# A change to a kernel

A Trainium2 kernel in raw Bass for eight cores. Each change is traced through the code before it is run; then its result is given, and at the end why.

## The inputs

From the reference program:

~~~python
kernel_name = 'mk_xattn_seq_d2_seqx_r4_d8e294'
~~~

The reference program's inputs, by name, type and shape, before any split over the cores:

~~~text
x: float32 [8, 256, 512]
ctx_2048: float32 [8, 256, 512]
L0_xattn_Wq: float32 [32, 256]
L0_xattn_bq: float32 [32]
L0_xattn_Wk: float32 [32, 256]
L0_xattn_bk: float32 [32]
L0_xattn_Wv: float32 [256, 256]
L0_xattn_bv: float32 [256]
L1_xattn_ln1_w: float32 [512]
L1_xattn_ln1_b: float32 [512]
L1_xattn_ln2_w: float32 [512]
L1_xattn_ln2_b: float32 [512]
L1_xattn_maa_x: float32 [512]
L1_xattn_maa_w1: float32 [512, 160]
L1_xattn_maa_w2: float32 [5, 32, 512]
L1_xattn_maa_stack: float32 [1, 5, 512]
L1_xattn_time_decay: float32 [512]
L1_xattn_td_w1: float32 [512, 64]
L1_xattn_td_w2: float32 [64, 512]
L1_xattn_u: float32 [32, 16, 1]
L1_xattn_Wr: float32 [512, 512]
L1_xattn_Wk: float32 [512, 512]
L1_xattn_Wv: float32 [512, 512]
L1_xattn_Wg: float32 [512, 512]
L1_xattn_Wo: float32 [512, 512]
L1_xattn_gn_w: float32 [512]
L1_xattn_gn_b: float32 [512]
L1_xattn_ffn_maa_k: float32 [512]
L1_xattn_ffn_maa_r: float32 [512]
L1_xattn_Wfk: float32 [512, 512]
L1_xattn_Wfr: float32 [512, 512]
L1_xattn_Wfv: float32 [512, 512]
~~~

## The kernel

This version passes the check below. Parts that the changes do not touch are left out, as marked.

~~~python
from contextlib import ExitStack
import concourse.bass as bass
from concourse import mybir
ALU = mybir.AluOpType
ACT = mybir.ActivationFunctionType
AX_X = mybir.AxisListType.X
F32 = mybir.dt.float32
NCORES = 8
P = 128
TOK, E = 256, 512
NH = 2
T = TOK // NH
NT = E // P
DQ = 32
H, D = 32, 16
SL = E // P
G = D // SL
DM, DD = 32, 64
NMIX = 5
MIX_K, MIX_W, MIX_V, MIX_R, MIX_G = range(NMIX)
ROW = TOK + 1
HROW = T + 1
HT = T // 2
T1 = HT + 1
DVE_KV = 2
SROWS = 4
PAIR = 2
GP = 2
CROWS = GP * SL
NCH = SL * G // GP
NS = 6
EPS = 1e-5
LAST_COLS = 160
FILL = 128
VECS = ["ln1_w", "ln1_b", "maa_x", "time_decay", "u", "gn_w", "gn_b", "ln2_w", "ln2_b", "ffn_k", "ffn_r"]
IDENT0 = 0
BV0 = IDENT0 + P
VEC0 = BV0 + NH
MAA0 = VEC0 + len(VECS) * SL
CONST_W = MAA0 + NMIX * SL
HEADS_W = H + 2 * P
STATE_W = SL * D + 2 * SL
FRONT_BANKS = {(0, "xnT"): 0, (0, "w1"): 1, (0, "m2"): 2, (0, "m1"): 6, (0, "m0"): 0, (0, "m3"): 5, (0, "v0"): 1, (0, "v1"): 3, (0, "v2"): 4, (0, "v3"): 7,
               (0, "td1"): 2, (0, "spread0"): 1, (0, "td2"): 2, (0, "k0"): 6, (0, "spread1"): 3, (1, "xnT"): 0, (0, "spread2"): 4, (0, "spread3"): 6,
               (0, "k"): 1, (0, "w1b"): 6, (1, "w1"): 0, (0, "m4"): 6, (1, "m2"): 2, (1, "m0"): 0, (0, "r"): 7, (1, "v"): 4,
               (1, "m1"): 2, (1, "m3"): 0, (1, "k"): 3, (1, "td1"): 2, (1, "td2"): 0, (0, "g"): 6, (1, "r"): 2, (1, "m4"): 0, (1, "g"): 0, (0, "fk"): 0}
FRONT = list(FRONT_BANKS)
AT = {use: i for i, use in enumerate(FRONT)}
FILLS = {"load": 8, "shift": 4, "h": 2, "mix": 7}
_INS = ["wqk", "bqk", "ctx", "x", "wv", "consts", "heads", "state", "maa_w1", "maa_w2", "td_w1", "td_w2",
        "Wv", "Wk", "Wr", "Wg", "Wo", "Wfk", "Wfr", "Wfv"]
def xattn_rwkv_kernel(nc, io, out_dram):
    with ExitStack() as ctx:
        def sb(name, *shape):
            return ctx.enter_context(nc.sbuf_tensor(name, list(shape), F32))
        def sem(name):
            return ctx.enter_context(nc.semaphore(name))
        states = sb("states", P, NS, CROWS, T)
        pairs = sb("pairs", P, NCH, CROWS, T1)
        wqk = states[:, 0:1, :, :].rearrange("p b r t -> p (b r t)")[:, 0:NH * 2 * P].rearrange("p (c d) -> p c d", d=2 * P)
        bqk = sb("bqk", P, 2)
        wv = sb("wv", P, NH, TOK)
        consts = sb("consts", P, CONST_W)
        heads = sb("heads", P, HEADS_W)
        state_in = sb("state_in", P, STATE_W)
        maa_w1 = sb("maa_w1", P, SL, NMIX * DM)
# ... lines 67 to 75 left out
        maa_stack = consts[:, MAA0:MAA0 + NMIX * SL].rearrange("p (f s) -> p f s", s=SL)
# ... lines 77 to 79 left out
        eps_col = sb("eps_col", P, 1)
        half_neg = sb("half_neg", P, 1)
# ... lines 82 to 92 left out
        ln_stat, ln_mv, ln_var, ln_rstd = sb("ln_stat", P, NH, 6), sb("ln_mv", P, NH, 2), sb("ln_var", P, NH), sb("ln_rstd", P, NH)
        xa, sx = sb("xa", P, SL, ROW), sb("sx", P, SL, TOK)
# ... lines 95 to 121 left out
        bank = [ctx.enter_context(nc.psum_tensor(f"bank{i}", [P, 512], F32)) for i in range(8)]
# ... lines 123 to 128 left out
        FV_COLS = (slice(0, E - LAST_COLS), slice(E - LAST_COLS, E))
        q_bank, k_bank, out_bank, value_bank = bank[0], bank[1], (bank[4], bank[5]), (bank[6], bank[7])
        score_bank, attnT_bank = bank[2:6], bank[0:4]
        def slots(ps):
            return ps[:, :].rearrange("p (s t) -> p s t", t=T)
        def toks(h):
            return slice(h * T, (h + 1) * T)
        def halves(x):
            return x.rearrange("p s (m e) -> p s m e", e=2)
        def firsts(x):
            return halves(x)[:, :, :, 0]
        def seconds(x):
            return halves(x)[:, :, :, 1]
        w_qk, ctx_landed, w_bqk, w_v0, w_const, w_heads, w_state, w_mix = (sem(n) for n in [
            "w_qk", "ctx_landed", "w_bqk", "w_v0", "w_const", "w_heads", "w_state", "w_mix"])
        x_landed = [sem(f"x{c}_landed") for c in range(NH)]
        w_landed = {n: sem(f"{n}_landed") for n in ["Wv", "Wk", "Wr", "Wg", "Wo", "Wfk", "Wfr", "Wfv"]}
        spread_ready = sem("spread_ready")
        vrep_landed = [sem(f"vrep{gp}_landed") for gp in range(G // GP)]
        out_stored = sem("out_stored")
        consts_set = sem("consts_set")
        q_filled, k_filled, q_ready, k_ready_a, v0_filled, vT_ready = sem("q_filled"), sem("k_filled"), sem("q_ready"), sem("k_ready_a"), sem("v0_filled"), sem("vT_ready")
        scores_filled, max_ready, exp_ready, sum_inv_ready = sem("scores_filled"), sem("max_ready"), sem("exp_ready"), sem("sum_inv_ready")
        attn_ready, attnT_filled = sem("attn_ready"), sem("attnT_filled")
        attnT_ready = [sem(f"attnT{n}_ready") for n in range(NT)]
        attn_filled, x_mid_ready = sem("attn_filled"), sem("x_mid_ready")
        front_filled = sem("front_filled")
        stat_ready, mv_ready, lvar_ready, lrstd_ready, xn_ready = (sem(n) for n in ["stat_ready", "mv_ready", "lvar_ready", "lrstd_ready", "xn_ready"])
        xa_prev_ready = sem("xa_prev_ready")
        xa_ready, sx_ready, sx1_ready, sx1_scaled, xx1_ready = (sem(n) for n in ["xa_ready", "sx_ready", "sx1_ready", "sx1_scaled", "xx1_ready"])
        xx_ready, ha_ready, hb_ready = sem("xx_ready"), sem("ha_ready"), [sem(f"hb{h}_ready") for h in range(NH)]
        mixed = [sem(f"mixed{f}") for f in range(NMIX)]
        xm_ready = [sem(f"xm{f}_ready") for f in range(NMIX)]
        slot_mixed, xv_ready = sem("slot_mixed"), sem("xv_ready")
        tw_ready, rate_ready, decay_ready, first_decay_ready = sem("tw_ready"), sem("rate_ready"), sem("decay_ready"), sem("first_decay_ready")
        w_ready, pair_decay_ready, pair_decay0_ready = sem("w_ready"), sem("pair_decay_ready"), sem("pair_decay0_ready")
        k_ready, v_ready, k_second_ready = sem("k_ready"), sem("v_ready"), sem("k_second_ready")
        k_first0_ready, k_first_ready = sem("k_first0_ready"), sem("k_first_ready")
        gate_ready, gate_w_ready = sem("gate_ready"), sem("gate_w_ready")
        pool_kv_ready, added, pool_added = sem("pool_kv_ready"), sem("added"), sem("pool_added")
# ... lines 169 to 187 left out
        DRAINED = {"xnT": (xa_ready, SL), "w1": (ha_ready, 1), "w1b": (hb_ready[0], 1), "k0": (k_second_ready, 1), "r": (prod_ready, NCH),
# ... lines 189 to 191 left out
        KEYS_READY = (2, 3)
        def drained(h, use):
            if use == "k":
                return k_second_ready, KEYS_READY[h]
            if use == "v":
                return v_ready, SL + 1
            if h == 0 and use in ("v0", "v1", "v2", "v3"):
                return v_ready, int(use[1]) + 1
            if use == "m2":
                return (xm_ready[MIX_V], 1) if h > 0 else (slot_mixed, SL)
            if use == "w1" and h > 0:
                return hb_ready[1], 1
            s, per = DRAINED[use]
            return s, (h + 1) * per
        def front_bank(h, use):
            return bank[FRONT_BANKS[h, use]]
        def filled(h, use):
            return AT[h, use] + 1
        def buf(h, c):
            return (h * NCH + c) % NS
        def products_of(h, c):
            return states[:, c, :, :] if h * NCH + c < DVE_KV else products_now
        def decay_rows(n):
            return decay_bank[n % 2][:, 0:SROWS * T1].rearrange("p (a t) -> p a t", t=T1)
        def kv_operands(h, c):
            s, gp = divmod(c, G // GP)
            v_rows = vrep[:, gp * GP:(gp + 1) * GP, :, toks(h)].rearrange("p g s t -> p (g s) t")
            k_row = k_mod[:, s, toks(h)].unsqueeze(1).to_broadcast([P, CROWS, T])
            return products_of(h, c)[:, :, :], v_rows, k_row
        def add_operands(h, c):
            two = halves(products_of(h, c)[:, :, :])
            return pairs[:, c, :, 1:T1], two[:, :, :, 0], two[:, :, :, 1]
        block = ctx.enter_context(nc.Block())
        @block.sync
        def _(sp):
            def load(dst, src, s):
                sp.dma_start(dst, src).then_inc(s, 16)
            load(wqk, io["wqk"], w_qk)
            load(ctx_in[:], io["ctx"].rearrange("(c p) n -> p c n", p=P), ctx_landed)
            for c in range(NH):
                load(x_in[:, c, :], io["x"][c * P:(c + 1) * P, :], x_landed[c])
            load(bqk[:], io["bqk"], w_bqk)
            load(wv[:], io["wv"], w_v0)
            load(consts[:], io["consts"], w_const)
            load(state_in[:], io["state"], w_state)
            load(maa_w1[:], io["maa_w1"], w_mix)
            load(maa_w2a[:], io["maa_w2"][0:P, :, :], w_mix)
            load(maa_w2b, io["maa_w2"][P:P + DM, :, :], w_mix)
            load(td_w1[:], io["td_w1"], w_mix)
            load(td_w2, io["td_w2"], w_mix)
            for n in ["Wv", "Wk", "Wr"]:
                load(w_proj[n][:], io[n], w_landed[n])
            load(heads[:], io["heads"], w_heads)
            load(w_proj["Wg"][:], io["Wg"], w_landed["Wg"])
            load(w_tok["Wo"][:], io["Wo"], w_landed["Wo"])
            load(w_proj["Wfk"][:], io["Wfk"], w_landed["Wfk"])
            for n in ["Wfr", "Wfv"]:
                load(w_tok[n][:], io[n], w_landed[n])
            sp.wait_ge(v_ready, SL + 1)
            for g in range(G):
                for to in range(G):
                    sp.dma_start(vrep[H * to:H * (to + 1), g, :, toks(1)], v_sb[H * g:H * (g + 1), :, toks(1)]).then_inc(vrep_landed[g // GP], 16)
            for h in range(NH):
                for c, cols in enumerate(FV_COLS):
                    sp.wait_ge(out_ready, h * len(FV_COLS) + c + 1)
                    sp.dma_start(out_dram[toks(h), cols], x_res[:, h, cols]).then_inc(out_stored, 16)
            sp.wait_ge(out_stored, 16 * NH * len(FV_COLS))
        W_MIX = 16 * 5
        CONSTS_SET = 4
        @block.tensor
        def _(pe):
            mm = nc.tensor.matmul
            def fill(n, idle=fill_bank):
                for _ in range(n):
                    mm(idle[:, 0:FILL], ones[:, 0:P], ones[:, :], start=True, stop=True)
            def attention_values(m):
                pe.wait_ge(w_v0, 16)
                for c in range(NH):
                    last = mm(value_bank[m // 2][:, (m % 2) * TOK:(m % 2 + 1) * TOK], ctx_in[:, c, m * P:(m + 1) * P], wv[:, c, :], start=(c == 0), stop=(c == NH - 1))
                last.then_inc(v0_filled, 1)
            def attention_scores():
                pe.wait_ge(w_qk, 16)
                pe.wait_ge(ctx_landed, 16)
                for c in range(NH):
                    last = mm(k_bank[:, :], wqk[:, c, P:2 * P], ctx_in[:, c, :], start=(c == 0), stop=(c == NH - 1))
                last.then_inc(k_filled, 1)
                for c in range(NH):
                    pe.wait_ge(x_landed[c], 16)
                    last = mm(q_bank[:, :], wqk[:, c, 0:P], x_in[:, c, :], start=(c == 0), stop=(c == NH - 1))
                last.then_inc(q_filled, 1)
                attention_values(0)
                pe.wait_ge(q_ready, 1)
                pe.wait_ge(k_ready_a, 1)
                for n in range(NT):
                    rows = slice(n * DQ, (n + 1) * DQ)
                    mm(score_bank[n][:, :], q_rep[rows, n * P:(n + 1) * P], k_rep[rows, :], start=True, stop=True).then_inc(scores_filled, 1)
                for m in range(1, NT):
                    attention_values(m)
# ... lines 290 to 306 left out
            def attention_out_wide(h):
                for m in range(NT):
                    last = mm(out_bank[h][:, :], vT[:, m, toks(h)], exp_T[:, :, m * P:(m + 1) * P], start=(m == 0), stop=(m == NT - 1))
                last.then_inc(attn_filled, 1)
            def claim(h, use):
                ps = FRONT_BANKS[h, use]
                before = [u for u in FRONT[:AT[h, use]] if FRONT_BANKS[u] == ps]
                if before:
                    pe.wait_ge(*drained(*before[-1]))
                return bank[ps]
            def front_xnT(h):
                pe.wait_ge(xn_ready, h + 1)
                ps = slots(claim(h, "xnT"))
                for s in range(SL):
                    last = nc.tensor.transpose(ps[:, s, :], xn[:, h, s * P:(s + 1) * P], ident)
                last.then_inc(front_filled, 1)
            def front_w1_first():
                pe.wait_ge(w_mix, W_MIX)
                ps = claim(0, "w1")
                for s in range(SL):
                    pe.wait_ge(xx_ready, s + 1)
                    last = mm(ps[:, 0:T], maa_w1[:, s, 0:P], xx[:, s, :], start=(s == 0), stop=(s == SL - 1))
                last.then_inc(front_filled, 1)
            def front_w1_gate():
                ps = claim(0, "w1b")
                for s in range(SL):
                    last = mm(ps[DD:DD + DM, 0:T], maa_w1[:, s, P:NMIX * DM], xx[:, s, :], start=(s == 0), stop=(s == SL - 1))
                last.then_inc(front_filled, 1)
            def front_w1(h):
# ... lines 336 to 340 left out
                for s in range(SL):
                    last = mm(ps[DD:DD + DM, T:2 * T], maa_w1[:, s, P:NMIX * DM], xx1[:, s, :], start=(s == 0), stop=(s == SL - 1))
                last.then_inc(front_filled, 1)
            def mix(h, *group):
                if MIX_G in group:
                    pe.wait_ge(hb_ready[h], 1)
                else:
                    pe.wait_ge(ha_ready, h + 1)
                if h > 0:
                    pe.wait_ge(hb_ready[1], 1)
                ps = [slots(claim(h, f"m{f}")) for f in group]
                for s in range(SL):
                    for f, of in zip(group, ps):
                        lo = f * DM % P
                        w2, hid = (maa_w2a, h_a) if f * DM < P else (maa_w2b, h_b)
                        last = mm(of[:, s, :], w2[lo:lo + DM, s, :], hid[lo:lo + DM, toks(h)], start=True, stop=True)
                        if s == SL - 1:
                            last.then_inc(front_filled, 1)
            def first_values():
                pe.wait_ge(w_landed["Wv"], 16)
                for s in range(SL):
                    pe.wait_ge(xv_ready, s + 1)
                    for o in range(SL):
                        ps = claim(0, f"v{o}") if s == 0 else front_bank(0, f"v{o}")
                        last = mm(ps[:, 0:T], w_proj["Wv"][:, s, o, :], xm[MIX_V][:, s, :], start=(s == 0), stop=(s == SL - 1))
                        if s == SL - 1:
                            last.then_inc(front_filled, 1)
            def project(h, use, name, f, outs=range(SL), last_part=True):
                pe.wait_ge(w_landed[name], 16)
                pe.wait_ge(xm_ready[f], h + 1 if f != MIX_V else 1)
                ps = slots(claim(h, use))
                for o in outs:
                    for s in range(SL):
                        last = mm(ps[:, o, :], w_proj[name][:, s, o, :], xm[f][:, s, :], start=(s == 0), stop=(s == SL - 1))
                if last_part:
                    last.then_inc(front_filled, 1)
            def spread(g):
                pe.wait_ge(v_ready, SL)
                ps = claim(0, f"spread{g}")
                for to in range(G):
                    last = mm(ps[H * to:H * (to + 1), :], ident[:, H * g:H * (g + 1)], v_sb[:, :, toks(0)], start=True, stop=True)
                last.then_inc(front_filled, 1)
            def td_hidden(h):
                pe.wait_ge(xm_ready[MIX_W], h + 1)
                ps = claim(h, "td1")
                for s in range(SL):
                    last = mm(ps[0:DD, 0:T], td_w1[:, s, :], xm[MIX_W][:, s, :], start=(s == 0), stop=(s == SL - 1))
                last.then_inc(front_filled, 1)
            def td_out(h):
                pe.wait_ge(tw_ready, h + 1)
                ps = slots(claim(h, "td2"))
                for s in range(SL):
                    last = mm(ps[:, s, :], td_w2[:, s, :], tw[:, toks(h)], start=True, stop=True)
                last.then_inc(front_filled, 1)
            def wkv_bonus(h):
                pe.wait_ge(w_heads, 16)
                pe.wait_ge(v_ready, SL + 1)
                pe.wait_ge(bonus_cross_ready, h + 1)
                for s in range(SL):
                    last = mm(head_bank[:, 0:T + HT], head_sum, bonus[:, s, :], start=(s == 0), stop=(s == SL - 1))
                last.then_inc(bonus_filled, 1)
# ... lines 402 to 414 left out
            def wkv_bonus_out(h):
                pe.wait_ge(bonus_v_ready, 2 * (h + 1))
                mm(reduce_bank[:, :], ident, bonus_v[:, :, toks(h)], start=False, stop=False)
                mm(seconds(slots(reduce_bank)), ident, bonus_v2[:, :, :], start=False, stop=False)
# ... lines 419 to 423 left out
            def token_sum(ps, x, w, slots_of, first, last, cols=slice(0, E)):
                for s in slots_of:
                    done = mm(ps[:, cols], x[:, s], w[:, s, cols], start=(first and s == slots_of[0]), stop=(last and s == slots_of[-1]))
                return done
# ... lines 428 to 433 left out
            def back_bias(h, slots_of, cols=slice(0, E)):
                pe.wait_ge(w_landed["Wo"], 16)
                pe.wait_ge(gate_b_ready, (h + 1) * SL)
                token_sum(wo_bank, gate_b[:, :, toks(h)], w_tok["Wo"], slots_of, False, False, cols)
# ... lines 438 to 479 left out
            def back_fv(h, c, slots_of=range(SL)):
# ... lines 481 to 485 left out
                else:
                    pe.wait_ge(scanned, NH * NCH * GP)
                cols = FV_COLS[c]
                for s in slots_of:
# ... lines 490 to 501 left out
            attention_out_wide(1)
            front_xnT(0)
            fill(FILLS["shift"])
            front_w1_first()
            fill(FILLS["h"])
            mix(0, MIX_V, MIX_W, MIX_K, MIX_R)
            fill(FILLS["mix"])
            first_values()
            td_hidden(0)
            spread(0)
            td_out(0)
            project(0, "k0", "Wk", MIX_K, range(0, 1))
            spread(1)
            front_xnT(1)
            spread(2)
            spread(3)
            project(0, "k", "Wk", MIX_K, range(1, SL))
            front_w1_gate()
            front_w1(1)
            mix(0, MIX_G)
# ... lines 522 to 569 left out
        def _(dve):
            v = nc.vector
            def attention():
                dve.wait_ge(w_bqk, 16)
                dve.wait_ge(q_filled, 1)
                v.tensor_scalar(q_rep, q_bank[:, :], bqk[:, 0:1], None, ALU.add).then_inc(q_ready, 1)
                row_max(0)
                row_max(1)
                invert(0)
                row_max(2)
                invert(1)
                row_max(3)
                invert(2)
                attn_copy(0)
                invert(3)
                attn_copy(1)
                attn_copy(3)
            def row_max(n):
                dve.wait_ge(scores_filled, n + 1)
                v.tensor_reduce(neg_max[:, n:n + 1], score_bank[n][:, :], AX_X, ALU.max, negate=True).then_inc(max_ready, 1)
            def invert(n):
                dve.wait_ge(exp_ready, n + 1)
                v.reciprocal(sum_inv[:, n:n + 1], row_sum[:, n:n + 1]).then_inc(sum_inv_ready, 1)
            def attn_copy(n):
                dve.wait_ge(attnT_filled, n + 1)
                v.tensor_copy(exp_T[:, n, :], attnT_bank[n][:, :]).then_inc(attnT_ready[n], 1)
            def attention_residual(h):
                dve.wait_ge(w_const, 16)
                dve.wait_ge(attn_filled, h + 1)
                v.scalar_tensor_tensor(x_res[:, h, :], out_bank[h][:, :], bv[:, h:h + 1], x_in[:, h, :], ALU.add, ALU.add).then_inc(x_mid_ready, 1)
            def normalise(dst, h, mean, inv_std, done):
                v.tensor_scalar(dst[:, h, :].rearrange("p (s g h) -> p h g s", s=SL, g=G), x_res[:, h, :].rearrange("p (h g s) -> p h g s", s=SL, g=G),
                                mean, inv_std, ALU.subtract, ALU.mult).then_inc(done, 1)
            def front_ln(h):
                dve.wait_ge(x_mid_ready, h + 1)
                v.bn_stats(ln_stat[:, h, :], x_res[:, h, :]).then_inc(stat_ready, 1)
                dve.wait_ge(stat_ready, h + 1)
                v.bn_aggr(ln_mv[:, h, :], ln_stat[:, h, :]).then_inc(mv_ready, 1)
                dve.wait_ge(mv_ready, h + 1)
                v.tensor_scalar(ln_var[:, h:h + 1], ln_mv[:, h, 1:2], EPS, None, ALU.add).then_inc(lvar_ready, 1)
            def front_ln_apply(h):
                dve.wait_ge(lrstd_ready, h + 1)
                normalise(xn, h, ln_mv[:, h, 0:1], ln_rstd[:, h:h + 1], xn_ready)
            def front_tokens(h):
                dve.wait_ge(w_const, 16)
                dve.wait_ge(xa_prev_ready, 1)
                for s in range(SL):
                    now = xa[:, s, h * T + 1:(h + 1) * T + 1]
                    dve.wait_ge(xa_ready, s + 1)
                    v.tensor_tensor(sx[:, s, toks(h)], xa[:, s, h * T:(h + 1) * T], now, ALU.subtract).then_inc(sx_ready, 1)
                    dve.wait_ge(sx_ready, s + 1)
                    v.scalar_tensor_tensor(xx[:, s, :], sx[:, s, toks(h)], vecs["maa_x"][:, s:s + 1], now, ALU.mult, ALU.add).then_inc(xx_ready, 1)
            def mix(h, f):
                if h > 0:
                    dve.wait_ge(sx1_ready, 1)
                ps = slots(front_bank(h, f"m{f}"))
                dve.wait_ge(front_filled, filled(h, f"m{f}"))
                for s in range(SL):
                    v.scalar_tensor_tensor(ps[:, s, :], ps[:, s, :], maa_stack[:, f, s:s + 1], sx[:, s, toks(h)], ALU.add, ALU.mult).then_inc(mixed[f], 1)
                done = h + 1 if f != MIX_V else 1
                dve.wait_ge(mixed[f], done * SL)
                if (h, f) == (1, MIX_G):
                    dve.wait_ge(front_filled, filled(0, "g"))
                v.tensor_tensor(xm[f][:, :, :], ps, xa[:, :, h * T + 1:(h + 1) * T + 1], ALU.add).then_inc(xm_ready[f], 1)
            def mix_values():
                dve.wait_ge(front_filled, filled(0, "m2"))
                x, ps = xm[MIX_V], slots(front_bank(0, "m2"))
                for s in range(SL):
                    v.scalar_tensor_tensor(x[:, s, :], ps[:, s, :], maa_stack[:, MIX_V, s:s + 1], sx[:, s, toks(0)], ALU.add, ALU.mult).then_inc(slot_mixed, 1)
                    dve.wait_ge(slot_mixed, s + 1)
                    v.tensor_tensor(x[:, s, :], x[:, s, :], xa[:, s, 1:T + 1], ALU.add).then_inc(xv_ready, 1)
            def first_decay():
                dve.wait_ge(w_ready, 1)
                v.tensor_tensor(pair_decay[:, 0, 0, 1:T1], firsts(w_tok1[:, 0:1, toks(0)])[:, 0, :], seconds(w_tok1[:, 0:1, toks(0)])[:, 0, :], ALU.mult).then_inc(pair_decay0_ready, 1)
                dve.wait_ge(xm_ready[MIX_R], 1)
                dve.wait_ge(pair_decay0_ready, 1)
                v.tensor_copy(decay_rows(0), pair_decay[:, 0, 0, :].unsqueeze(1).to_broadcast([P, SROWS, T1])).then_inc(first_decay_ready, 1)
            def first_key():
                dve.wait_ge(w_ready, 1)
                dve.wait_ge(k_ready, 1)
                some = slice(0, 1)
                v.tensor_tensor(firsts(k_mod[:, some, toks(0)]), firsts(k_sb[:, some, toks(0)]), seconds(w_tok1[:, some, toks(0)]), ALU.mult).then_inc(k_first0_ready, 1)
            def decay_of_pairs(h):
                some = slice(1, SL) if h == 0 else slice(0, SL)
                dve.wait_ge(w_ready, 2 + h)
                v.tensor_tensor(pair_decay[:, h, some, 1:T1], firsts(w_tok1[:, some, toks(h)]), seconds(w_tok1[:, some, toks(h)]), ALU.mult).then_inc(pair_decay_ready, 1)
            def wkv_bonus(h):
                dve.wait_ge(k_ready, KEYS_READY[h])
                dve.wait_ge(front_filled, filled(h, "r"))
                if h > 0:
                    dve.wait_ge(bonus_filled, h)
                ps = slots(front_bank(h, "r"))
                dve.wait_ge(uk_ready, (h + 1) * SL)
                v.tensor_tensor(bonus[:, :, 0:T], ps, bonus[:, :, 0:T], ALU.mult).then_inc(bonus_ready, SL)
                v.tensor_tensor(bonus[:, :, T:T + HT], seconds(ps), firsts(k_sb[:, :, toks(h)]), ALU.mult).then_inc(bonus_cross_ready, 1)
# ... lines 665 to 684 left out
            def wkv_add(h, c):
                dve.wait_ge(kv_ready, c + 1)
                v.tensor_tensor(*add_operands(h, c), ALU.add).then_inc(added, 1)
# ... lines 688 to 752 left out
            def back_ln_apply(h):
                dve.wait_ge(lrstd2_ready, h + 1)
                dve.wait_ge(x1_ready, h + 1)
                normalise(xn2, h, ln2_mv[:, h, 0:1], ln2_rstd[:, h:h + 1], xn2_ready)
# ... lines 757 to 763 left out
            def back_first_keys():
# ... lines 765 to 767 left out
                for s in range(SL):
                    v.scalar_tensor_tensor(xk2[:, s, 1:T], slots(shift_bank)[:, s, 1:T], ffn_vecs[:, 0, s:s + 1], xc[:, s, 2:T + 1], ALU.mult, ALU.add).then_inc(xk2_ready, 1)
            def back_receptance(h):
                now = xc[:, :, h * T + 1:(h + 1) * T + 1]
                dve.wait_ge(sx2_ready, SL)
                for s in range(SL):
                    v.scalar_tensor_tensor(xr2[:, s, toks(h)], sx2[:, s, toks(h)], vecs["ffn_r"][:, s:s + 1], now[:, s, :], ALU.mult, ALU.add).then_inc(xr2_ready, 1)
            def back_out(h):
                dve.wait_ge(th_ffn_ready, h + 1)
                for c, cols in enumerate(FV_COLS):
                    n = h * len(FV_COLS) + c + 1
                    dve.wait_ge(fv_filled, n)
                    v.scalar_tensor_tensor(th_ffn[:, h, cols], th_ffn[:, h, cols], 1.0, fv_bank[c][:, 0:cols.stop - cols.start], ALU.add, ALU.mult).then_inc(gated_ffn, 1)
                    dve.wait_ge(gated_ffn, n)
                    v.scalar_tensor_tensor(x_res[:, h, cols], th_ffn[:, h, cols], 0.5, x_res[:, h, cols], ALU.mult, ALU.add).then_inc(out_ready, 1)
            v.memset(ones[:, :], 1.0).then_inc(consts_set, 1)
            v.memset(eps_col[:, :], EPS).then_inc(consts_set, 1)
            v.memset(half_neg[:, :], -0.5).then_inc(consts_set, 1)
            v.memset(pair_decay[:, :, :, 0:1], 0.0).then_inc(consts_set, 1)
            dve.wait_ge(consts_set, CONSTS_SET)
            attention()
            attention_residual(0)
            front_ln(0)
            front_ln_apply(0)
            attention_residual(1)
            front_tokens(0)
            front_ln(1)
# ... lines 795 to 859 left out
        def _(act):
            a = nc.scalar.activation
            def attention_inputs():
                act.wait_ge(consts_set, CONSTS_SET)
                a(wait_col[:, :], half_neg[:, :], ACT.Exp)
                act.wait_ge(w_bqk, 16)
                act.wait_ge(k_filled, 1)
                a(k_rep, k_bank[:, :], ACT.Identity, bias=bqk[:, 1:2]).then_inc(k_ready_a, 1)
            def attention_exp(n):
                act.wait_ge(max_ready, n + 1)
                a(exp_n[:, n, :], score_bank[n][:, :], ACT.Exp, bias=neg_max[:, n:n + 1], accum_out=row_sum[:, n:n + 1]).then_inc(exp_ready, 1)
            def value_copy(c):
                act.wait_ge(v0_filled, 2 * c + 2)
                a(vT[:, 2 * c:2 * c + 2, :].rearrange("p m c -> p (m c)"), value_bank[c][:, :], ACT.Copy).then_inc(vT_ready, 1)
            def attn_copy(n):
                act.wait_ge(attnT_filled, n + 1)
                a(exp_T[:, n, :], attnT_bank[n][:, :], ACT.Copy).then_inc(attnT_ready[n], 1)
            def front_prev():
                act.wait_ge(w_state, 16)
                a(xa[:, :, 0], prev_att, ACT.Copy).then_inc(xa_prev_ready, 1)
            def front_xa(h):
                act.wait_ge(front_filled, filled(h, "xnT"))
                ps = slots(front_bank(h, "xnT"))
                for s in range(SL):
                    a(xa[:, s, h * T + 1:(h + 1) * T + 1], ps[:, s, :], ACT.Identity, bias=vecs["ln1_b"][:, s:s + 1], scale=vecs["ln1_w"][:, s:s + 1]).then_inc(xa_ready, 1)
            def front_h(h):
                act.wait_ge(front_filled, filled(h, "w1"))
                ps = front_bank(h, "w1")
                a(h_a[:, toks(h)], ps[:, 0:T], ACT.Tanh).then_inc(ha_ready, 1)
                if h > 0:
                    a(h_b[:, toks(h)], ps[DD:DD + DM, T:2 * T], ACT.Tanh).then_inc(hb_ready[1], 1)
            def front_h_gate():
                act.wait_ge(front_filled, filled(0, "w1b"))
                a(h_b[:, toks(0)], front_bank(0, "w1b")[DD:DD + DM, 0:T], ACT.Tanh).then_inc(hb_ready[0], 1)
            def td_hidden(h):
                act.wait_ge(front_filled, filled(h, "td1"))
                a(tw[:, toks(h)], front_bank(h, "td1")[0:DD, 0:T], ACT.Tanh).then_inc(tw_ready, 1)
            def td_rate(h, s):
                act.wait_ge(front_filled, filled(h, "td2"))
                if h > 0:
                    act.wait_ge(w_ready, 2)
                a(rate[:, s, :], slots(front_bank(h, "td2"))[:, s, :], ACT.Exp, bias=vecs["time_decay"][:, s:s + 1]).then_inc(rate_ready, 1)
            def td_token(h, some):
                act.wait_ge(rate_ready, h * SL + some.stop)
                a(w_tok1[:, some, toks(h)], rate[:, some, :], ACT.Exp, scale=-1.0).then_inc(w_ready, 1)
            def td_decay(h, s):
# ... lines 906 to 909 left out
                if n >= 2:
                    act.wait_ge(scanned, (n - 1) * (G // GP) * GP)
                a(decay_rows(n), pair_decay[:, h, s, :].unsqueeze(1).to_broadcast([P, SROWS, T1]), ACT.Copy).then_inc(decay_ready, 1)
            def shift_scale():
                act.wait_ge(sx1_ready, 1)
                for s in range(SL):
                    a(xx1[:, s, :], sx[:, s, toks(1)], ACT.Copy, scale=vecs["maa_x"][:, s:s + 1]).then_inc(sx1_scaled, 1)
            def evacuate(h, use, dst, ready):
                act.wait_ge(front_filled, filled(h, use))
                a(dst[:, :, toks(h)], slots(front_bank(h, use)), ACT.Copy).then_inc(ready, 1)
            def spread(g):
                act.wait_ge(front_filled, filled(0, f"spread{g}"))
                a(vrep[:, g, :, toks(0)], slots(front_bank(0, f"spread{g}")), ACT.Copy).then_inc(spread_ready, 1)
            def first_values():
                for o in range(SL):
                    act.wait_ge(front_filled, filled(0, f"v{o}"))
                    a(v_sb[:, o, toks(0)], front_bank(0, f"v{o}")[:, 0:T], ACT.Copy).then_inc(v_ready, 1)
# ... lines 927 to 931 left out
            def front_gate(h):
                act.wait_ge(front_filled, filled(h, "g"))
                a(gate[:, :, toks(h)], slots(front_bank(h, "g")), ACT.Silu).then_inc(gate_ready, 1)
# ... lines 935 to 942 left out
            def wkv_finish(h):
                act.wait_ge(reduced, (h + 1) * SL)
                for q in range(0, SL, PAIR):
                    a(y[:, q:q + PAIR, toks(h)], slots(reduce_bank)[:, q:q + PAIR, :], ACT.Copy).then_inc(y_ready, PAIR)
            def back_x1(h):
                act.wait_ge(stat2_ready, h + 1)
                a(x_res[:, h, :], wo_bank[:, :], ACT.Copy).then_inc(x1_ready, 1)
# ... lines 950 to 954 left out
            def bring_sqrt():
                a(wait_col[:, :], eps_col[:, :], ACT.Sqrt)
            def back_gstd(h):
                act.wait_ge(var_filled, h + 1)
                a(rstd[:, toks(h)], var_of, ACT.Sqrt, bias=eps_col[:, 0:1]).then_inc(gstd_ready, 1)
# ... lines 960 to 974 left out
            def back_scale_shift():
                act.wait_ge(xk2_ready, SL)
                for s in range(SL):
                    a(xr2[:, s, 1:T], slots(shift_bank)[:, s, 1:T], ACT.Copy, scale=ffn_vecs[:, 1, s:s + 1]).then_inc(xr2_scaled, 1)
# ... lines 979 to 997 left out
            def back_th(h):
                act.wait_ge(fr_filled, h + 1)
                act.wait_ge(weighted, NH)
                a(th_ffn[:, h, :], fr_bank[h][:, :], ACT.Tanh, scale=0.5).then_inc(th_ffn_ready, 1)
            attention_inputs()
            attention_exp(0)
            attention_exp(1)
            value_copy(0)
            attention_exp(2)
            attention_exp(3)
            value_copy(1)
            attn_copy(2)
            front_prev()
            front_xa(0)
            front_h(0)
            first_values()
            td_hidden(0)
            spread(0)
            td_rate(0, 0)
            td_token(0, slice(0, 1))
# ... lines 1018 to 1066 left out
        @block.gpsimd
        def _(pool):
            g_ = nc.gpsimd
            def ln_power(h, var, rstd_col, lvar_s, lrstd_s):
                pool.wait_ge(lvar_s, h + 1)
                g_.tensor_tensor(rstd_col[:, h:h + 1], var[:, h:h + 1], half_neg[:, 0:1], ALU.pow).then_inc(lrstd_s, 1)
            def row0_first():
                g_.tensor_copy(pairs[:, :, :, 0], state0.rearrange("p (c r) -> p c r", r=CROWS)).then_inc(row0_ready, 1)
            def row0(c):
                pool.wait_ge(prod_ready, c + 2)
                g_.tensor_copy(pairs[:, c:c + 2, :, 0], pairs[:, c:c + 2, :, HT]).then_inc(row0_ready, 1)
            def keys(h):
                some = slice(1, SL) if h == 0 else slice(0, SL)
                pool.wait_ge(k_ready, KEYS_READY[h])
                pool.wait_ge(w_ready, 2 + h)
                g_.tensor_tensor(firsts(k_mod[:, some, toks(h)]), firsts(k_sb[:, some, toks(h)]), seconds(w_tok1[:, some, toks(h)]), ALU.mult).then_inc(k_first_ready, 1)
            def products(h, c):
                s, gp = divmod(c, G // GP)
                if h == 0 and s == 0:
                    pool.wait_ge(k_first0_ready, 1)
                    pool.wait_ge(k_second_ready, 1)
                else:
                    pool.wait_ge(k_first_ready, h + 1)
                    pool.wait_ge(k_second_ready, KEYS_READY[h])
                if h == 0:
                    pool.wait_ge(spread_ready, GP * (gp + 1))
                else:
                    pool.wait_ge(vrep_landed[gp], 16 * GP * G)
# ... lines 1095 to 1103 left out
            def ffn_scales():
                for i, n in enumerate(["ffn_k", "ffn_r"]):
                    g_.tensor_tensor(ffn_vecs[:, i, :], vecs[n], vecs["ln2_w"], ALU.mult).then_inc(ffn_vecs_ready, 1)
            def first_token():
                pool.wait_ge(xc_ready, 1 + SL)
                g_.tensor_tensor(ffn_first[:, 0, :], xc[:, :, 0], xc[:, :, 1], ALU.subtract).then_inc(sx2_first_ready, 1)
                pool.wait_ge(sx2_first_ready, 1)
                for i, n in enumerate(["ffn_k", "ffn_r"]):
                    g_.tensor_tensor(ffn_first[:, 1 + i, :], ffn_first[:, 0, :], vecs[n], ALU.mult).then_inc(first_scaled, 1)
                pool.wait_ge(first_scaled, 2)
                for i, x in enumerate([xk2, xr2]):
                    g_.tensor_tensor(x[:, :, 0], ffn_first[:, 1 + i, :], xc[:, :, 1], ALU.add).then_inc(first_added, 1)
            def receptance_add():
                pool.wait_ge(xr2_scaled, SL)
                g_.tensor_tensor(xr2[:, :, 1:T], xr2[:, :, 1:T], xc[:, :, 2:T + 1], ALU.add).then_inc(xr2_ready, SL)
            def front_shift():
                pool.wait_ge(xa_ready, NH * SL)
                g_.tensor_tensor(sx[:, :, toks(1)], xa[:, :, T:2 * T], xa[:, :, T + 1:2 * T + 1], ALU.subtract).then_inc(sx1_ready, 1)
            def front_input():
                pool.wait_ge(sx1_scaled, SL)
                g_.tensor_tensor(xx1[:, :, :], xx1[:, :, :], xa[:, :, T + 1:2 * T + 1], ALU.add).then_inc(xx1_ready, 1)
            pool.wait_ge(consts_set, CONSTS_SET)
            for n in range(NT):
                pool.wait_ge(sum_inv_ready, n + 1)
                g_.tensor_scalar(exp_n[:, n, :], exp_n[:, n, :], sum_inv[:, n:n + 1], 1.0, ALU.mult, ALU.mult).then_inc(attn_ready, 1)
            for h in range(NH):
                ln_power(h, ln_var, ln_rstd, lvar_ready, lrstd_ready)
            pool.wait_ge(w_const, 16)
            pool.wait_ge(v0_filled, NT)
            g_.tensor_tensor(shift_diff[:, 1:T], ident[:, 0:T - 1], ident[:, 1:T], ALU.subtract).then_inc(shift_diff_ready, 1)
            pool.wait_ge(w_state, 16)
            row0_first()
            ffn_scales()
# ... lines 1137 to 1157 left out
def kernel(**inputs):
# ... lines 1159 to 1162 left out
    def t(name):
        return np.asarray(inputs[name])
    def channels(w, axis):
        shape = w.shape
        w = w.reshape(shape[:axis] + (H, G, SL) + shape[axis + 1:]).swapaxes(axis, axis + 1)
        return w.reshape(shape[:axis] + (P, SL) + shape[axis + 1:])
    def by_partition(w):
        return w.reshape(w.shape[0] // P, P, -1).swapaxes(0, 1)
    def proj(name):
        return channels(channels(t(name).T, 1), 0).swapaxes(2, 3)
    pre0, pre1 = "L0_xattn_", "L1_xattn_"
    part = np.arange(P)
    same_head = (part[:, None] % H == part[None, :] % H).astype(np.float32)
    column = {n: channels(t(pre1 + {"ffn_k": "ffn_maa_k", "ffn_r": "ffn_maa_r"}.get(n, n)).reshape(E), 0) for n in VECS}
    stack = channels(t(pre1 + "maa_stack").reshape(NMIX, E), 1).transpose(1, 0, 2).reshape(P, NMIX * SL)
    arrays = {
        "wqk": np.concatenate([by_partition(t(pre0 + "Wq").T)] * (P // DQ) + [by_partition(t(pre0 + "Wk").T)] * (P // DQ), axis=2),
        "bqk": np.concatenate([np.stack([t(pre0 + "bq"), t(pre0 + "bk")], axis=1)] * (P // DQ), axis=0),
        "wv": by_partition(t(pre0 + "Wv").T),
        "consts": np.concatenate([np.eye(P, dtype=np.float32), by_partition(t(pre0 + "bv").reshape(TOK, 1))[:, :, 0]] + [column[n] for n in VECS] + [stack], axis=1),
        "heads": np.concatenate([same_head[:, 0:H], same_head, same_head * np.float32(1.0 / D)], axis=1),
        "maa_w1": channels(t(pre1 + "maa_w1"), 0),
        "maa_w2": channels(t(pre1 + "maa_w2").reshape(NMIX * DM, E), 1).transpose(0, 2, 1),
# ... lines 1186 to 1195 left out
    for core in range(NCORES):
        c = context[core]
        states = c[2:2 + D].reshape(H, G, SL * D).swapaxes(0, 1).reshape(P, SL * D)
# ... lines 1199 to 1201 left out
    io = {n: nc.dram_tensor(f"in_{n}", given[0][f"in_{n}"].shape, _mybir.dt.from_np(given[0][f"in_{n}"].dtype), kind="ExternalInput").ap() for n in _INS}
    out = nc.dram_tensor("out", (TOK, E), _mybir.dt.float32, kind="ExternalOutput").ap()
# ... lines 1204 to 1207 left out
~~~

## The check

Each version is built for the chip and then run in the instruction-level simulator with its race detector on. The run must end, and the outputs must be finite and agree with the reference within bounds. A version can fail by a data race, a semaphore race, a deadlock, NaN or inf, wrong values, a read of memory that it has not written, or a refusal by the build. The simulator fills memory that was never written with NaN and refuses most reads of bytes that still belong to an earlier tile.

## Change 1, to the kernel above

~~~diff
--- before.py
+++ after.py
@@ -41,12 +41,13 @@
 HEADS_W = H + 2 * P
 STATE_W = SL * D + 2 * SL
 FRONT_BANKS = {(0, "xnT"): 0, (0, "w1"): 1, (0, "m2"): 2, (0, "m1"): 6, (0, "m0"): 0, (0, "m3"): 5, (0, "v0"): 1, (0, "v1"): 3, (0, "v2"): 4, (0, "v3"): 7,
-               (0, "td1"): 2, (0, "spread0"): 1, (0, "td2"): 2, (0, "k0"): 6, (0, "spread1"): 3, (1, "xnT"): 0, (0, "spread2"): 4, (0, "spread3"): 6,
+               (0, "td1"): 2, (0, "spread0"): 1, (0, "td2"): 2, (0, "k0"): 6, (0, "spread1"): 3, (0, "td2s"): 2, (1, "xnT"): 0, (0, "spread2"): 4, (0, "spread3"): 6,
                (0, "k"): 1, (0, "w1b"): 6, (1, "w1"): 0, (0, "m4"): 6, (1, "m2"): 2, (1, "m0"): 0, (0, "r"): 7, (1, "v"): 4,
                (1, "m1"): 2, (1, "m3"): 0, (1, "k"): 3, (1, "td1"): 2, (1, "td2"): 0, (0, "g"): 6, (1, "r"): 2, (1, "m4"): 0, (1, "g"): 0, (0, "fk"): 0}
 FRONT = list(FRONT_BANKS)
+VALUE_SLOT_BANK = {0: 4, 1: 7}
 AT = {use: i for i, use in enumerate(FRONT)}
-FILLS = {"load": 8, "shift": 4, "h": 2, "mix": 7}
+FILLS = {"load": 12, "shift": 4, "h": 2}
 _INS = ["wqk", "bqk", "ctx", "x", "wv", "consts", "heads", "state", "maa_w1", "maa_w2", "td_w1", "td_w2",
         "Wv", "Wk", "Wr", "Wg", "Wo", "Wfk", "Wfr", "Wfv"]
 def xattn_rwkv_kernel(nc, io, out_dram):
@@ -57,6 +58,7 @@
             return ctx.enter_context(nc.semaphore(name))
         states = sb("states", P, NS, CROWS, T)
         pairs = sb("pairs", P, NCH, CROWS, T1)
+        wqk_in = states[:, 1:2, :, :].rearrange("p b r t -> p (b r t)")[:, 0:2 * NH * DQ].rearrange("p (n d) -> p n d", d=DQ)
         wqk = states[:, 0:1, :, :].rearrange("p b r t -> p (b r t)")[:, 0:NH * 2 * P].rearrange("p (c d) -> p c d", d=2 * P)
         bqk = sb("bqk", P, 2)
         wv = sb("wv", P, NH, TOK)
@@ -147,6 +149,7 @@
         vrep_landed = [sem(f"vrep{gp}_landed") for gp in range(G // GP)]
         out_stored = sem("out_stored")
         consts_set = sem("consts_set")
+        wqk_ready = sem("wqk_ready")
         q_filled, k_filled, q_ready, k_ready_a, v0_filled, vT_ready = sem("q_filled"), sem("k_filled"), sem("q_ready"), sem("k_ready_a"), sem("v0_filled"), sem("vT_ready")
         scores_filled, max_ready, exp_ready, sum_inv_ready = sem("scores_filled"), sem("max_ready"), sem("exp_ready"), sem("sum_inv_ready")
         attn_ready, attnT_filled = sem("attn_ready"), sem("attnT_filled")
@@ -154,12 +157,13 @@
         attn_filled, x_mid_ready = sem("attn_filled"), sem("x_mid_ready")
         front_filled = sem("front_filled")
         stat_ready, mv_ready, lvar_ready, lrstd_ready, xn_ready = (sem(n) for n in ["stat_ready", "mv_ready", "lvar_ready", "lrstd_ready", "xn_ready"])
+        first_std_ready = sem("first_std_ready")
         xa_prev_ready = sem("xa_prev_ready")
         xa_ready, sx_ready, sx1_ready, sx1_scaled, xx1_ready = (sem(n) for n in ["xa_ready", "sx_ready", "sx1_ready", "sx1_scaled", "xx1_ready"])
         xx_ready, ha_ready, hb_ready = sem("xx_ready"), sem("ha_ready"), [sem(f"hb{h}_ready") for h in range(NH)]
         mixed = [sem(f"mixed{f}") for f in range(NMIX)]
         xm_ready = [sem(f"xm{f}_ready") for f in range(NMIX)]
-        slot_mixed, xv_ready = sem("slot_mixed"), sem("xv_ready")
+        slot_filled, slot_mixed, xv_ready = sem("slot_filled"), sem("slot_mixed"), sem("xv_ready")
         tw_ready, rate_ready, decay_ready, first_decay_ready = sem("tw_ready"), sem("rate_ready"), sem("decay_ready"), sem("first_decay_ready")
         w_ready, pair_decay_ready, pair_decay0_ready = sem("w_ready"), sem("pair_decay_ready"), sem("pair_decay0_ready")
         k_ready, v_ready, k_second_ready = sem("k_ready"), sem("v_ready"), sem("k_second_ready")
@@ -199,6 +203,10 @@
                 return v_ready, int(use[1]) + 1
             if use == "m2":
                 return (xm_ready[MIX_V], 1) if h > 0 else (slot_mixed, SL)
+            if use == "td2" and h == 0:
+                return rate_ready, 1
+            if use == "td2s":
+                return rate_ready, SL
             if use == "w1" and h > 0:
                 return hb_ready[1], 1
             s, per = DRAINED[use]
@@ -226,7 +234,7 @@
         def _(sp):
             def load(dst, src, s):
                 sp.dma_start(dst, src).then_inc(s, 16)
-            load(wqk, io["wqk"], w_qk)
+            load(wqk_in.rearrange("p (c n) d -> p c (n d)", n=2), io["wqk"], w_qk)
             load(ctx_in[:], io["ctx"].rearrange("(c p) n -> p c n", p=P), ctx_landed)
             for c in range(NH):
                 load(x_in[:, c, :], io["x"][c * P:(c + 1) * P, :], x_landed[c])
@@ -270,7 +278,7 @@
                     last = mm(value_bank[m // 2][:, (m % 2) * TOK:(m % 2 + 1) * TOK], ctx_in[:, c, m * P:(m + 1) * P], wv[:, c, :], start=(c == 0), stop=(c == NH - 1))
                 last.then_inc(v0_filled, 1)
             def attention_scores():
-                pe.wait_ge(w_qk, 16)
+                pe.wait_ge(wqk_ready, 1)
                 pe.wait_ge(ctx_landed, 16)
                 for c in range(NH):
                     last = mm(k_bank[:, :], wqk[:, c, P:2 * P], ctx_in[:, c, :], start=(c == 0), stop=(c == NH - 1))
@@ -353,7 +361,11 @@
                     for f, of in zip(group, ps):
                         lo = f * DM % P
                         w2, hid = (maa_w2a, h_a) if f * DM < P else (maa_w2b, h_b)
-                        last = mm(of[:, s, :], w2[lo:lo + DM, s, :], hid[lo:lo + DM, toks(h)], start=True, stop=True)
+                        early = (h, f) == (0, MIX_V) and s in VALUE_SLOT_BANK
+                        into = bank[VALUE_SLOT_BANK[s]][:, 0:T] if early else of[:, s, :]
+                        last = mm(into, w2[lo:lo + DM, s, :], hid[lo:lo + DM, toks(h)], start=True, stop=True)
+                        if early:
+                            last.then_inc(slot_filled, 1)
                         if s == SL - 1:
                             last.then_inc(front_filled, 1)
             def first_values():
@@ -362,6 +374,9 @@
                     pe.wait_ge(xv_ready, s + 1)
                     for o in range(SL):
                         ps = claim(0, f"v{o}") if s == 0 else front_bank(0, f"v{o}")
+                        for slot, b in VALUE_SLOT_BANK.items():
+                            if s == 0 and b == FRONT_BANKS[0, f"v{o}"]:
+                                pe.wait_ge(slot_mixed, slot + 1)
                         last = mm(ps[:, 0:T], w_proj["Wv"][:, s, o, :], xm[MIX_V][:, s, :], start=(s == 0), stop=(s == SL - 1))
                         if s == SL - 1:
                             last.then_inc(front_filled, 1)
@@ -386,10 +401,10 @@
                 for s in range(SL):
                     last = mm(ps[0:DD, 0:T], td_w1[:, s, :], xm[MIX_W][:, s, :], start=(s == 0), stop=(s == SL - 1))
                 last.then_inc(front_filled, 1)
-            def td_out(h):
+            def td_out(h, use="td2", slots_of=range(SL)):
                 pe.wait_ge(tw_ready, h + 1)
-                ps = slots(claim(h, "td2"))
-                for s in range(SL):
+                ps = slots(claim(h, use))
+                for s in slots_of:
                     last = mm(ps[:, s, :], td_w2[:, s, :], tw[:, toks(h)], start=True, stop=True)
                 last.then_inc(front_filled, 1)
             def wkv_bonus(h):
@@ -505,13 +520,13 @@
             front_w1_first()
             fill(FILLS["h"])
             mix(0, MIX_V, MIX_W, MIX_K, MIX_R)
-            fill(FILLS["mix"])
             first_values()
             td_hidden(0)
             spread(0)
-            td_out(0)
+            td_out(0, "td2", range(0, 1))
             project(0, "k0", "Wk", MIX_K, range(0, 1))
             spread(1)
+            td_out(0, "td2s", range(1, SL))
             front_xnT(1)
             spread(2)
             spread(3)
@@ -584,6 +599,9 @@
                 invert(3)
                 attn_copy(1)
                 attn_copy(3)
+            def weights_four_times():
+                dve.wait_ge(w_qk, 16)
+                v.tensor_copy(wqk.rearrange("p c (n a d) -> p (c n) a d", n=2, d=DQ), wqk_in.unsqueeze(2).to_broadcast([P, 2 * NH, P // DQ, DQ])).then_inc(wqk_ready, 1)
             def row_max(n):
                 dve.wait_ge(scores_filled, n + 1)
                 v.tensor_reduce(neg_max[:, n:n + 1], score_bank[n][:, :], AX_X, ALU.max, negate=True).then_inc(max_ready, 1)
@@ -605,9 +623,14 @@
                 v.bn_stats(ln_stat[:, h, :], x_res[:, h, :]).then_inc(stat_ready, 1)
                 dve.wait_ge(stat_ready, h + 1)
                 v.bn_aggr(ln_mv[:, h, :], ln_stat[:, h, :]).then_inc(mv_ready, 1)
+                if h == 0:
+                    return
                 dve.wait_ge(mv_ready, h + 1)
                 v.tensor_scalar(ln_var[:, h:h + 1], ln_mv[:, h, 1:2], EPS, None, ALU.add).then_inc(lvar_ready, 1)
             def front_ln_apply(h):
+                if h == 0:
+                    dve.wait_ge(first_std_ready, 1)
+                    v.reciprocal(ln_rstd[:, 0:1], ln_var[:, 0:1]).then_inc(lrstd_ready, 1)
                 dve.wait_ge(lrstd_ready, h + 1)
                 normalise(xn, h, ln_mv[:, h, 0:1], ln_rstd[:, h:h + 1], xn_ready)
             def front_tokens(h):
@@ -632,10 +655,15 @@
                     dve.wait_ge(front_filled, filled(0, "g"))
                 v.tensor_tensor(xm[f][:, :, :], ps, xa[:, :, h * T + 1:(h + 1) * T + 1], ALU.add).then_inc(xm_ready[f], 1)
             def mix_values():
-                dve.wait_ge(front_filled, filled(0, "m2"))
                 x, ps = xm[MIX_V], slots(front_bank(0, "m2"))
                 for s in range(SL):
-                    v.scalar_tensor_tensor(x[:, s, :], ps[:, s, :], maa_stack[:, MIX_V, s:s + 1], sx[:, s, toks(0)], ALU.add, ALU.mult).then_inc(slot_mixed, 1)
+                    if s in VALUE_SLOT_BANK:
+                        dve.wait_ge(slot_filled, s + 1)
+                        of = bank[VALUE_SLOT_BANK[s]][:, 0:T]
+                    else:
+                        dve.wait_ge(front_filled, filled(0, "m2"))
+                        of = ps[:, s, :]
+                    v.scalar_tensor_tensor(x[:, s, :], of, maa_stack[:, MIX_V, s:s + 1], sx[:, s, toks(0)], ALU.add, ALU.mult).then_inc(slot_mixed, 1)
                     dve.wait_ge(slot_mixed, s + 1)
                     v.tensor_tensor(x[:, s, :], x[:, s, :], xa[:, s, 1:T + 1], ALU.add).then_inc(xv_ready, 1)
             def first_decay():
@@ -785,6 +813,7 @@
             v.memset(half_neg[:, :], -0.5).then_inc(consts_set, 1)
             v.memset(pair_decay[:, :, :, 0:1], 0.0).then_inc(consts_set, 1)
             dve.wait_ge(consts_set, CONSTS_SET)
+            weights_four_times()
             attention()
             attention_residual(0)
             front_ln(0)
@@ -877,6 +906,9 @@
             def front_prev():
                 act.wait_ge(w_state, 16)
                 a(xa[:, :, 0], prev_att, ACT.Copy).then_inc(xa_prev_ready, 1)
+            def first_std():
+                act.wait_ge(mv_ready, 1)
+                a(ln_var[:, 0:1], ln_mv[:, 0, 1:2], ACT.Sqrt, bias=eps_col[:, 0:1]).then_inc(first_std_ready, 1)
             def front_xa(h):
                 act.wait_ge(front_filled, filled(h, "xnT"))
                 ps = slots(front_bank(h, "xnT"))
@@ -895,7 +927,7 @@
                 act.wait_ge(front_filled, filled(h, "td1"))
                 a(tw[:, toks(h)], front_bank(h, "td1")[0:DD, 0:T], ACT.Tanh).then_inc(tw_ready, 1)
             def td_rate(h, s):
-                act.wait_ge(front_filled, filled(h, "td2"))
+                act.wait_ge(front_filled, filled(h, "td2s" if h == 0 and s > 0 else "td2"))
                 if h > 0:
                     act.wait_ge(w_ready, 2)
                 a(rate[:, s, :], slots(front_bank(h, "td2"))[:, s, :], ACT.Exp, bias=vecs["time_decay"][:, s:s + 1]).then_inc(rate_ready, 1)
@@ -1008,6 +1040,8 @@
             value_copy(1)
             attn_copy(2)
             front_prev()
+            bring_sqrt()
+            first_std()
             front_xa(0)
             front_h(0)
             first_values()
@@ -1070,6 +1104,9 @@
             def ln_power(h, var, rstd_col, lvar_s, lrstd_s):
                 pool.wait_ge(lvar_s, h + 1)
                 g_.tensor_tensor(rstd_col[:, h:h + 1], var[:, h:h + 1], half_neg[:, 0:1], ALU.pow).then_inc(lrstd_s, 1)
+            def first_power():
+                pool.wait_ge(lvar_ready, 1)
+                g_.tensor_tensor(ln_rstd[:, 1:2], ln_var[:, 1:2], half_neg[:, 0:1], ALU.pow).then_inc(lrstd_ready, 1)
             def row0_first():
                 g_.tensor_copy(pairs[:, :, :, 0], state0.rearrange("p (c r) -> p c r", r=CROWS)).then_inc(row0_ready, 1)
             def row0(c):
@@ -1126,8 +1163,7 @@
             for n in range(NT):
                 pool.wait_ge(sum_inv_ready, n + 1)
                 g_.tensor_scalar(exp_n[:, n, :], exp_n[:, n, :], sum_inv[:, n:n + 1], 1.0, ALU.mult, ALU.mult).then_inc(attn_ready, 1)
-            for h in range(NH):
-                ln_power(h, ln_var, ln_rstd, lvar_ready, lrstd_ready)
+            first_power()
             pool.wait_ge(w_const, 16)
             pool.wait_ge(v0_filled, NT)
             g_.tensor_tensor(shift_diff[:, 1:T], ident[:, 0:T - 1], ident[:, 1:T], ALU.subtract).then_inc(shift_diff_ready, 1)
@@ -1176,7 +1212,7 @@
     column = {n: channels(t(pre1 + {"ffn_k": "ffn_maa_k", "ffn_r": "ffn_maa_r"}.get(n, n)).reshape(E), 0) for n in VECS}
     stack = channels(t(pre1 + "maa_stack").reshape(NMIX, E), 1).transpose(1, 0, 2).reshape(P, NMIX * SL)
     arrays = {
-        "wqk": np.concatenate([by_partition(t(pre0 + "Wq").T)] * (P // DQ) + [by_partition(t(pre0 + "Wk").T)] * (P // DQ), axis=2),
+        "wqk": np.concatenate([by_partition(t(pre0 + "Wq").T), by_partition(t(pre0 + "Wk").T)], axis=2),
         "bqk": np.concatenate([np.stack([t(pre0 + "bq"), t(pre0 + "bk")], axis=1)] * (P // DQ), axis=0),
         "wv": by_partition(t(pre0 + "Wv").T),
         "consts": np.concatenate([np.eye(P, dtype=np.float32), by_partition(t(pre0 + "bv").reshape(TOK, 1))[:, :, 0]] + [column[n] for n in VECS] + [stack], axis=1),
~~~

### Trace

1. The diff, in order.
   - `FRONT_BANKS` gains `(0, "td2s"): 2` after `spread1`. `VALUE_SLOT_BANK = {0: 4, 1: 7}` is new. `FILLS` loses "mix", and "load" becomes 12.
   - `wqk_in` is a view of `states[:, 1:2]`; the DMA now targets it. `wqk_ready` is new, and PE waits on it.
   - `first_std_ready` and `slot_filled` are new semaphores.
   - `drained` gets `td2` for h=0 (`rate_ready`, 1) and `td2s` (`rate_ready`, 4).
   - PE `mix` sends value slots 0 and 1 to banks 4 and 7. `first_values` waits on `slot_mixed`. `td_out` is split in two.
   - DVE gets `weights_four_times`, a reciprocal in `front_ln_apply(0)`, an early return in `front_ln(0)`, and new waits in `mix_values`.
   - ACT gets `bring_sqrt`, `first_std`, and a new wait in `td_rate`.
   - Pool gets `first_power` in place of two `ln_power` calls.
   - The host array `wqk` shrinks.

2. Weight shapes. `by_partition(Wq.T)` is [128, 2, 32]; concatenated with Wk on axis 2 it is [128, 2, 64]. The destination `wqk_in.rearrange("p (c n) d -> p c (n d)", n=2)` splits 4 into 2×2 and gives [128, 2, 64], which matches. The block order is c0q, c0k, c1q, c1k. `wqk` has 2 columns of 256, read as (n=2, a=4, d=32) with steps c 256, n 128. Since 2·128 = 256, (c n) merges, giving [128, 4, 4, 32]. The source is [128, 4, 1, 32] broadcast to the same shape. Row c, n=0 fills columns 0..127 with four copies of Wq, and n=1 fills 128..255 with Wk. That is the old host layout.

3. Does `wqk_in` overlap anything? One `states` slot is CROWS·T = 8·128 = 1024 elements; `wqk` takes 512 of slot 0 and `wqk_in` 128 of slot 1, so the copy is not overlapping. `products_of(0, 1)` writes slot 1 much later, from keys and values that descend from `wqk_ready`. `q_rep` and `k_rep` are views whose base is not printed. Their writers wait on `q_filled` and `k_filled`, which come after PE's `wait_ge(wqk_ready, 1)`, so even a shared slot would be ordered. The other definitions on the omitted lines cannot be judged.

4. The copy's order. DVE waits `w_qk` 16, copies, then increments `wqk_ready`. PE waits for 1 before reading `wqk`. DVE needs only the DMA, so no cycle forms. Both operands are SBUF fp32 at element-aligned offsets.

5. First layer norm. `bn_aggr` increments `mv_ready` to 1 and the function returns. ACT waits `mv_ready` 1 and writes `ln_var[:, 0:1]` = sqrt(var + eps). `eps_col` is covered by ACT's `consts_set` wait. DVE waits `first_std_ready` 1, takes the reciprocal and increments `lrstd_ready`. `normalise` then waits 1. The mean column is read without a direct DVE wait on `mv_ready`, but ACT's wait on it precedes `first_std_ready`. The value is (var + eps)^-0.5, as before.

6. Can the Pool increment of `lrstd_ready` satisfy DVE's wait for 1? `first_power` waits `lvar_ready` 1. The only remaining increment of it is in `front_ln(1)`, since h=0 returns first. `front_ln(1)` stands after `front_ln_apply(0)` in DVE's queue. So Pool's increment is causally after DVE's first wait, and the wait for 2 needs both. Pool reads column 1, which DVE wrote, while ACT used column 0.

7. Does ACT's new wait block anything needed for `mv_ready`? Before it ACT has issued the exponentials, both value copies and `attn_copy(2)`. DVE's own copies cover 0, 1 and 3. The residual, stats and aggregate then need no later ACT work. It closes without a cycle. `bring_sqrt` writes `wait_col` after the earlier Exp, and ACT's waits on `max_ready` order the two (ACT's `k_ready_a`, PE's `scores_filled`, DVE's `max_ready`); nothing printed reads it.

8. PE `mix(0, V, W, K, R)`. At s=0, V goes to bank 4, columns 0..127, `slot_filled` 1. At s=1, V goes to bank 7, `slot_filled` 2. At s=2 and 3, V goes to bank 2, and s=3 increments `front_filled` to 3. W, K and R use banks 6, 0 and 5. DVE reads bank 4 after `slot_filled` 1, bank 7 after 2, and bank 2 after `front_filled` ≥ 3. No later mix matmul writes bank 4 or 7, so there is no same-bank overlap. This is what the Trainium skill's PSUM page demands of two engines.

9. Who held banks 4 and 7 before? Bank 4 was `out_bank[0]`, read by `attention_residual(0)`. PE waited `xn_ready` 1, which follows `x_mid_ready` 1. Bank 7 was `value_bank[1]`, read by ACT's `value_copy(1)`. ACT issues that before `first_std` on its FIFO; PE has since waited on `xa_ready`-derived `xx_ready` and on `ha_ready`, both behind it. Which bank `fill_bank` is cannot be seen, but PE writes it, PE matmuls complete in program order, and the fill between mix and values is gone.

10. Who takes them next? In `first_values` at s=0, o=2 is bank 4 and waits `slot_mixed` 1; o=3 is bank 7 and waits `slot_mixed` 2. DVE reaches 2 from `slot_filled` 2, already issued, so no cycle. At s=1..3 they accumulate in the same banks with one start each. `td1` in bank 2 waits `slot_mixed` 4.

11. Numbering. PE order is td1, spread0, td2, k0, spread1, td2s, xnT(1), spread2, spread3. `FRONT` has the same order, so `filled` stays exact, one increment each.

12. Split decay. td2 writes slot 0 of bank 2. ACT reads it after `filled(0, "td2")`, making `rate_ready` 1. td2s claims bank 2 with td2 as predecessor, so PE waits 1 and then writes slots 1..3. `td_rate(0, 1)` waits td2s. `(1, "m2")` finds td2s as its predecessor and waits `rate_ready` 4. Starting new groups clears bits, not slot 0's data, and slot 0 has been consumed.

13. Could td2s deadlock? It needs `td_rate(0, 0)`, which ACT issues after first values, `td_hidden(0)` and `spread(0)`, all fed by earlier PE work. Between td2 and td2s, k0 needs bank 6 drained of m1, and spread1 needs `v_ready` ≥ 2. `first_decay` needs `w_ready` 1, made from slot 0 alone. No printed link runs back.

14. Weighing. The riskiest new access is DVE's read of banks 4 and 7 before the mix group ends. The `slot_filled` waits and the `pe.wait_ge(slot_mixed, slot + 1)` line close it on both sides. Remaining doubt lies in the omitted ACT and DVE lists, and in any other use of `FILLS["mix"]`. No fault follows from the printed lines; the forecast is a pass.

Verdict before the run: it passes the check (chance of passing: 87 in 100).

### Result

The version passed the check.

## Why change 1 passed

A near version failed with a data race:

~~~text
PsumBankConflict: PSUM bank conflict (core 0): DVE READ(bank2) and the earlier PE WRITE(bank2) both use PSUM bank 2, partitions 0-31, and nothing orders them: the earlier instruction is PE instruction #91 and engine DVE is only synchronized with PE instructions through #79.
Prior Instruction I-235 :  PE Matmult out=[dt.float32@bank2_set+384:[[512, 128], [1, 128]]] in=[dt.float32@h_a_set+16384:[[256, 32], [1, 128]], dt.float32@maa_w2a_set+33152:[[512, 32], [1, 128]]] start_tensor_calc=True stop_tensor_calc=True tile_size=(32, 128) tile_position=(64, 0)  update:S[front_filled]++1
[cut]
~~~

From that version to this one:

~~~diff
--- before.py
+++ after.py
@@ -46,4 +46,5 @@
                (1, "m1"): 2, (1, "m3"): 0, (1, "k"): 3, (1, "td1"): 2, (1, "td2"): 0, (0, "g"): 6, (1, "r"): 2, (1, "m4"): 0, (1, "g"): 0, (0, "fk"): 0}
 FRONT = list(FRONT_BANKS)
+VALUE_SLOT_BANK = {0: 4, 1: 7}
 AT = {use: i for i, use in enumerate(FRONT)}
 FILLS = {"load": 12, "shift": 4, "h": 2}
@@ -361,9 +362,11 @@
                         lo = f * DM % P
                         w2, hid = (maa_w2a, h_a) if f * DM < P else (maa_w2b, h_b)
-                        last = mm(of[:, s, :], w2[lo:lo + DM, s, :], hid[lo:lo + DM, toks(h)], start=True, stop=True)
+                        early = (h, f) == (0, MIX_V) and s in VALUE_SLOT_BANK
+                        into = bank[VALUE_SLOT_BANK[s]][:, 0:T] if early else of[:, s, :]
+                        last = mm(into, w2[lo:lo + DM, s, :], hid[lo:lo + DM, toks(h)], start=True, stop=True)
+                        if early:
+                            last.then_inc(slot_filled, 1)
                         if s == SL - 1:
                             last.then_inc(front_filled, 1)
-                        elif (h, f) == (0, MIX_V):
-                            last.then_inc(slot_filled, 1)
             def first_values():
                 pe.wait_ge(w_landed["Wv"], 16)
@@ -372,4 +375,7 @@
                     for o in range(SL):
                         ps = claim(0, f"v{o}") if s == 0 else front_bank(0, f"v{o}")
+                        for slot, b in VALUE_SLOT_BANK.items():
+                            if s == 0 and b == FRONT_BANKS[0, f"v{o}"]:
+                                pe.wait_ge(slot_mixed, slot + 1)
                         last = mm(ps[:, 0:T], w_proj["Wv"][:, s, o, :], xm[MIX_V][:, s, :], start=(s == 0), stop=(s == SL - 1))
                         if s == SL - 1:
@@ -652,9 +658,11 @@
                 x, ps = xm[MIX_V], slots(front_bank(0, "m2"))
                 for s in range(SL):
-                    if s < SL - 1:
+                    if s in VALUE_SLOT_BANK:
                         dve.wait_ge(slot_filled, s + 1)
+                        of = bank[VALUE_SLOT_BANK[s]][:, 0:T]
                     else:
                         dve.wait_ge(front_filled, filled(0, "m2"))
-                    v.scalar_tensor_tensor(x[:, s, :], ps[:, s, :], maa_stack[:, MIX_V, s:s + 1], sx[:, s, toks(0)], ALU.add, ALU.mult).then_inc(slot_mixed, 1)
+                        of = ps[:, s, :]
+                    v.scalar_tensor_tensor(x[:, s, :], of, maa_stack[:, MIX_V, s:s + 1], sx[:, s, toks(0)], ALU.add, ALU.mult).then_inc(slot_mixed, 1)
                     dve.wait_ge(slot_mixed, s + 1)
                     v.tensor_tensor(x[:, s, :], x[:, s, :], xa[:, s, 1:T + 1], ALU.add).then_inc(xv_ready, 1)
~~~

The place most easily broken is DVE's early read of the value mix, taken before PE has finished the group. Slots 0 and 1 now leave bank 2: `into = bank[VALUE_SLOT_BANK[s]][:, 0:T] if early else of[:, s, :]` sends them to banks 4 and 7. DVE reads those after `dve.wait_ge(slot_filled, s + 1)`. It touches bank 2 only after `dve.wait_ge(front_filled, filled(0, "m2"))`, when PE's last write there is complete.

In the near version all four slots stayed in bank 2, and DVE began each of slots 0 to 2 on `slot_filled` alone. The message names that shape: DVE reads bank 2 while the PE write `bank2_set+384`, the slot 3 matmul that carries `front_filled`, is PE #91 and DVE is synchronised only through #79. Columns 384 to 511 are not those an early slot read needs, yet the bank is the same. The deciding rule is on the skill's PSUM page: two engines are kept apart per bank and 32-partition quadrant, whatever the address.

The borrowed banks are closed on the far side too: `pe.wait_ge(slot_mixed, slot + 1)` holds v2 (bank 4) and v3 (bank 7) until DVE has read them.

The trace in hindsight. The forecast was right. Step 8 decided it, with step 10 for the reuse of banks 4 and 7. Step 5's mean column, step 6's `lrstd_ready` order and step 12's waits hold when recounted. One statement is wrong in its number. Step 13 says spread1 needs `v_ready` ≥ 2; that is only the claim of bank 3, and `spread` first runs `pe.wait_ge(v_ready, SL)`, so it needs 4. `spread(0)` has already waited for the same count, so the conclusion stands. Step 3 is loose where it says `products_of(0, 1)` "writes slot 1 much later": with `DVE_KV = 2` the function returns the view `states[:, 1, :, :]`, so the slot is right, but the instruction that writes through it is not printed, so the lateness rests on unseen lines, as do the bases of `q_rep` and `k_rep`. Step 9 rests on the unseen `fill_bank`, and step 13 on the unprinted lists. The pass settles these for the simulator; on a chip they are not run.

To carry over. When a PE group is split so that another engine may read its first parts early, check that the parts still to be written lie in another PSUM bank or quadrant or wait for that read, and that the next matmul into each borrowed bank waits for that read.
